# A change to a kernel

A Trainium2 kernel in Tile for eight cores. Each change is traced through the code before it is run; then its result is given, and at the end why.

## The inputs

From the reference program:

~~~python
kernel_name = 'mk_metaformer_d1_conv_nhwc1024_r4_d81d26'
~~~

The reference program's inputs, by name, type and shape, before any split over the cores:

~~~text
x: bfloat16 [1, 64, 32, 256]
L0_conv_pairs: bfloat16 [1, 32, 32, 32]
L0_conv_ln_m_g: bfloat16 [64]
L0_conv_ln_m_b: bfloat16 [64]
L0_conv_ln_p_g: bfloat16 [32]
L0_conv_ln_p_b: bfloat16 [32]
L0_conv_Wq: bfloat16 [64, 64]
L0_conv_Wk: bfloat16 [64, 64]
L0_conv_Wv: bfloat16 [64, 64]
L0_conv_Wg: bfloat16 [64, 64]
L0_conv_bg: bfloat16 [64]
L0_conv_Wb: bfloat16 [32, 8]
L0_conv_Wo: bfloat16 [64, 64]
L0_conv_bo: bfloat16 [64]
L0_ffn_router_w: bfloat16 [256, 8]
L0_ffn_router_b: bfloat16 [8]
L0_ffn_gate_w: bfloat16 [8, 256, 512]
L0_ffn_gate_b: bfloat16 [8, 512]
L0_ffn_up_w: bfloat16 [8, 256, 512]
L0_ffn_up_b: bfloat16 [8, 512]
L0_ffn_down_w: bfloat16 [8, 512, 256]
L0_ffn_down_b: bfloat16 [8, 256]
~~~

## The kernel

This version passes the check below.

~~~python
import numpy as np
import ml_dtypes
from concourse import mybir
import concourse.bass as bass
from concourse.libnrt import PhysicalAddress
from concourse.replica_groups import get_dma_mask_from_physical, logical_to_physical_core_id
F = mybir.dt.float32
B = mybir.dt.bfloat16
H = mybir.dt.float16
ACT = mybir.ActivationFunctionType
ALU = mybir.AluOpType
AX = mybir.AxisListType
G8 = [list(range(8))]
def input_shard_spec():
    return {"x": (None, None, None, ("core_a", "core_b", "hbm"))}
def _consts():
    p = np.arange(128)
    eye = np.eye(128)
    bd64 = (p[:, None] // 64 == p[None, :] // 64).astype(np.float64)
    c1 = eye - bd64 / 64
    j1 = bd64 / 64
    ct = eye - 1.0 / 256
    jn = -np.ones((128, 128)) / 256
    jp = np.ones((128, 128)) / 256
    irep = ((p[:, None] >= 64) & (p[:, None] % 32 == p[None, :] % 32)
            & ((p[:, None] // 32) % 2 == (p[None, :] // 32) % 2)).astype(np.float64)
    onesbd = (p[:, None] // 32 == np.arange(32)[None, :] // 8).astype(np.float64)
    nsel = np.zeros((128, 4, 4, 32))
    for q in range(4):
        for h4 in range(4):
            nsel[q * 4 + h4, q, h4, :] = -1.0
    nsel = nsel.reshape(128, 512)
    wbm = (p[:, None] // 32 == np.arange(32)[None, :] // 8).astype(np.float64)
    lm = nsel
    rm = np.tile(irep, (1, 4))
    chn = np.concatenate([eye, lm, rm], axis=1).astype(np.float16)
    epsc = np.zeros((128, 1))
    left = 1e-5
    for i in range(3):
        epsc[i] = float(ml_dtypes.bfloat16(left))
        left -= float(epsc[i, 0])
    one = np.ones((128, 1))
    cb = np.concatenate([c1, j1, ct, jn, jp, eye, irep, onesbd, wbm, epsc, one], axis=1)
    offs = {}
    o = 0
    for n, w in (("c1", 128), ("j1", 128), ("ct", 128), ("jn", 128), ("jp", 128), ("eye", 128),
                 ("irep", 128), ("onesbd", 32), ("wbm", 32), ("epsc", 1), ("one", 1)):
        offs[n] = (o, w)
        o += w
    pair = np.concatenate([(p[:, None] % 2 == w2) * (p[:, None] // 2 == p[None, :] % 64) / 256.0 for w2 in range(2)], axis=1)
    mk = ((p[:, None] % 32) // 8 == np.arange(4)[None, :]).astype(np.float64)
    mv = (p[:, None] // 32 == np.arange(4)[None, :]) / np.sqrt(8.0)
    ms = (p[:, None] // 64 == np.arange(2)[None, :]).astype(np.float64)
    eps = np.tile(np.array([[1e-6, 1e-5]]), (128, 1))
    cf = np.concatenate([pair, mk, mv, ms, eps], axis=1).astype(np.float32)
    return cb.astype(ml_dtypes.bfloat16), offs, cf, chn
def kernel(tc, ins, outs):
    nc = tc.nc
    x = ins["x"][0]
    I = {k.replace("L0_conv_", "").replace("L0_ffn_", ""): v for k, v in ins.items()}
    out = outs[0][0]
    cbn, offs, cfn, chn = _consts()
    cbd = nc.inline_tensor(cbn, name="cb_const")
    cfd = nc.inline_tensor(cfn, name="cf_const")
    chd = nc.inline_tensor(chn, name="ch_const")
    ET = mybir.EngineType
    with tc.sbuf_pool(name="sb", bufs=1) as sb, tc.sbuf_pool(name="wk", bufs=3) as wk, \
            tc.manual_schedule(engines={ET.PE, ET.Activation, ET.DVE}):
        n_ps = [0]
        pool_a = tc.psum_pool(name="psa", bufs=8)
        psp = pool_a.__enter__()
        BUFS = {"b": 8}
        def bank(shape=(128, 512), dt=F, tag="b"):
            n_ps[0] += 1
            return psp.tile(list(shape), dt, name=f"ps{n_ps[0]}", tag=tag, bufs=BUFS[tag])
        def T(name, shape, dt=B):
            return sb.tile(list(shape), dt, name=name)
        xin = T("xin", [128, 1024])
        xf = x.rearrange("h w l -> h (w l)")
        zz = T("zz", [128, 512])
        nc.vector.memset(zz[:], 0.0)
        xs = T("xs", [128, 16, 32])
        nc.sync.dma_start(out=xs[:].rearrange("p w l -> p (w l)"), in_=bass.AP(xf.tensor, xf.offset, [[512, 128], [1, 512]]))
        nc.sync.dma_start(out=xin[:, 0:1008], in_=bass.AP(xf.tensor, xf.offset, [[16, 2], [1024, 64], [1, 1008]]))
        nc.scalar.preload_act_table_set("natural_log_exp_and_others")
        xv = xin[:].rearrange("p (w l) -> p w l", l=32)[:, :, 0:16]
        cf = T("cf", [128, cfn.shape[1]], F)
        cb = T("cb", [128, cbn.shape[1]])
        prs = T("prs", [128, 8, 32])
        nc.sync.dma_start(out=prs[:].rearrange("p a c -> p (a c)"),
                          in_=I["pairs"][0].rearrange("i (q a) c -> (i q) (a c)", q=4))
        nc.sync.dma_start(out=cb[:], in_=cbd[:, :])
        nc.sync.dma_start(out=cf[:], in_=cfd[:, :])
        vec = T("vec", [128, 4])
        for k, n in enumerate(("ln_m_g", "ln_m_b", "bg")):
            nc.sync.dma_start(out=vec[:, k:k + 1],
                                in_=I[n][:].unsqueeze(0).unsqueeze(2).broadcast_to([2, 64, 1]))
        def C(n):
            o, w = offs[n]
            return cb[:, o:o + w]
        pairm = (cf[:, 0:128], cf[:, 128:256])
        mk = cf[:, 256:260]
        mv = cf[:, 260:264]
        ms = cf[:, 264:266]
        eps6 = cf[:, 266:267]
        eps5 = cf[:, 267:268]
        def dup(w):
            return w[:, :].unsqueeze(0).broadcast_to([2, 64, 64])
        wall = T("wall", [128, 4, 64])
        wv = T("wv", [128, 64])
        for k, n in enumerate(("Wq", "Wk", "Wg")):
            nc.sync.dma_start(out=wall[:, k, :], in_=dup(I[n]))
        nc.sync.dma_start(out=wv[:], in_=dup(I["Wv"]))
        nc.sync.dma_start(out=wall[:, 3, :], in_=dup(I["Wo"]))
        ch = T("ch", [128, chn.shape[1]], H)
        nc.sync.dma_start(out=ch[:], in_=chd[:, :])
        eyeh = ch[:, 0:128]
        lmh = ch[:, 128:640]
        rmh = ch[:, 640:1152].rearrange("p (b n) -> p b n", b=4)
        pgb = T("pgb", [128, 2, 32])
        nc.gpsimd.dma_start(out=pgb[:, 0, :], in_=I["ln_p_g"][:].unsqueeze(0).broadcast_to([128, 32]))
        nc.gpsimd.dma_start(out=pgb[:, 1, :], in_=I["ln_p_b"][:].unsqueeze(0).broadcast_to([128, 32]))
        wbt = T("wbt", [128, 8])
        nc.gpsimd.dma_start(out=wbt[:], in_=I["Wb"][:, :].unsqueeze(0).broadcast_to([4, 32, 8]))
        bobc = T("bobc", [1, 64])
        nc.sync.dma_start(out=bobc[:], in_=I["bo"][:].unsqueeze(0))
        rb = T("rb", [128, 8])
        nc.sync.dma_start(out=rb[:], in_=I["router_b"][:].unsqueeze(0).broadcast_to([128, 8]))
        rw = T("rw", [128, 2, 8])
        gub = T("gub", [64, 128])
        dbt = T("dbt", [8, 256])
        for s in range(2):
            nc.sync.dma_start(out=rw[:, s, :],
                              in_=I["router_w"].rearrange("(r s p) e -> s r p e", r=8, s=2, p=16)[s])
        nc.sync.dma_start(out=gub[0:32, :], in_=I["gate_b"].rearrange("e (t p) -> (e t) p", p=128))
        nc.sync.dma_start(out=gub[32:64, :], in_=I["up_b"].rearrange("e (t p) -> (e t) p", p=128))
        nc.sync.dma_start(out=dbt[:], in_=I["down_b"][:, :])
        gw, uw, dw = [], [], []
        def load_expert(e, after=None):
            ld = []
            g_ = wk.tile([128, 2, 512], B, name="gw", bufs=8)
            u_ = wk.tile([128, 2, 512], B, name="uw", bufs=8)
            d_ = wk.tile([128, 4, 256], B, name="dw", bufs=8)
            for t_, n in ((g_, "gate_w"), (u_, "up_w")):
                src = I[n][e].rearrange("(r s p) i -> s r p i", r=8, s=2, p=16)
                for s in range(2):
                    ld.append(nc.sync.dma_start(out=t_[:, s, :], in_=src[s]))
            ld.append(nc.sync.dma_start(out=d_[:], in_=I["down_w"][e].rearrange("(t p) d -> p t d", p=128)))
            if after is not None:
                for i in ld:
                    tc.add_manual_dep(i.ins, after, mybir.DependencyInfo(
                        mybir.DependencyClass.Sync, mybir.DependencyReason.DATA), reason="behind the exchange")
            gw.append(g_)
            uw.append(u_)
            dw.append(d_)
        for e in range(4):
            load_expert(e)
        wvm = T("wvm", [128, 4, 2, 2, 4, 8])
        mx = T("mx", [128, 4, 128], H)
        ya = [T(f"ya{t}", [128, 7, 256]) for t in range(2)]
        bias = T("bias", [128, 4, 32], H)
        for t in range(2):
            nc.vector.memset(ya[t][:], 0.0)
        st = T("st", [128, 2, 16], F)
        sq = T("sq", [128, 16, 32], F)
        sta = T("sta", [128, 8, 32], F)
        nc.scalar.activation(sq[:], xs[:], ACT.Square)
        nc.vector.tensor_reduce(st[:, 0, :], xs[:], axis=AX.X, op=ALU.add)
        nc.vector.tensor_reduce(st[:, 1, :], sq[:], axis=AX.X, op=ALU.add)
        with tc.collective(replica_groups=G8, shared_outs=[sta[:]], sems=1, stream="st") as cc:
            (recv,) = cc.sems
            inc = cc.remote_dma_broadcast_einops(sta[:], st[:].rearrange("p a w -> p (a w)"),
                                                 remote_sem=recv, repeat="R p f -> S p R f")
            cc.wait_inc(recv, inc, acquire=[sta[:]])
        wps_ = bank()
        def warm(n, N=512):
            for _ in range(n):
                nc.tensor.matmul(wps_[:, 0:N], lhsT=zz[:, 0:128], rhs=zz[:, 0:N], start=True, stop=True,
                                 skip_group_check=True)
        warm(11)
        xcb = T("xcb", [128, 2, 2, 8, 16])
        for f in range(2):
            nc.scalar.copy(xcb[:, f].rearrange("p b a l -> p a b l"),
                           xv[:, f * 16:f * 16 + 16, :].rearrange("p (a b) l -> p a b l", b=2))
        pst = T("pst", [128, 4, 8], F)
        psq = T("psq", [128, 8, 32], F)
        pxc = T("pxc", [128, 8, 32], F)
        pxn = T("pxn", [128, 8, 32], H)
        nc.vector.tensor_reduce(pst[:, 0, :], prs[:], axis=AX.X, op=ALU.add)
        nc.vector.tensor_scalar_mul(pst[:, 0, :], pst[:, 0, :], 1.0 / 32)
        nc.vector.tensor_tensor(pxc[:], prs[:], pst[:, 0, :].unsqueeze(2).broadcast_to([128, 8, 32]), ALU.subtract)
        nc.scalar.activation(psq[:], pxc[:], ACT.Square)
        nc.vector.memset(wvm[:], 0.0)
        nc.vector.memset(bias[:], 0.0)
        vecf = T("vecf", [128, 4], F)
        nc.scalar.copy(vecf[:, 0:2], vec[:, 0:2])
        nc.scalar.activation(vecf[:, 2:3], vec[:, 2:3], ACT.Copy, scale=-1.0)
        sts = T("sts", [128, 32], F)
        nc.vector.tensor_reduce(sts[:], sta[:].rearrange("p r f -> p f r"), axis=AX.X, op=ALU.add)
        nc.vector.tensor_reduce(pst[:, 1, :], psq[:], axis=AX.X, op=ALU.add)
        mps = bank((128, 64))
        for w2 in range(2):
            nc.tensor.matmul(mps[:].rearrange("p (a s w) -> p s a w", a=2, s=2)[:, w2], lhsT=pairm[w2],
                             rhs=sts[:].rearrange("p (a w) -> p a w", a=2), start=True, stop=True,
                             skip_group_check=True)
        warm(5)
        m2 = T("m2", [128, 32], F)
        var = T("var", [128, 32], F)
        rst = T("rst", [128, 32], F)
        nc.scalar.activation(m2[:], mps[:, 0:32], ACT.Square)
        nc.vector.tensor_sub(var[:], mps[:, 32:64], m2[:])
        nc.scalar.activation(pst[:, 2, :], pst[:, 1, :], ACT.Ln, bias=eps5, scale=1.0 / 32)
        nc.scalar.activation(pst[:, 3, :], pst[:, 2, :], ACT.Exp, scale=-0.5)
        nc.gpsimd.tensor_tensor(pxc[:], pxc[:], pst[:, 3, :].unsqueeze(2).broadcast_to([128, 8, 32]), ALU.mult)
        nc.gpsimd.tensor_tensor(pxc[:], pxc[:], pgb[:, 0:1, :].broadcast_to([128, 8, 32]), ALU.mult)
        nc.gpsimd.tensor_tensor(pxn[:], pxc[:], pgb[:, 1:2, :].broadcast_to([128, 8, 32]), ALU.add)
        nc.scalar.activation(var[:], var[:], ACT.Ln, bias=eps6)
        nc.scalar.activation(rst[:], var[:], ACT.Exp, scale=-0.5)
        xc = T("xc", [128, 32, 16], F)
        xn = T("xn", [128, 32, 16], H)
        nc.vector.tensor_tensor(xc[:], xv, mps[:, 0:32].unsqueeze(2).broadcast_to([128, 32, 16]), ALU.subtract)
        for l0 in (0, 8):
            nc.vector.tensor_tensor(xn[:, :, l0:l0 + 8], xc[:, :, l0:l0 + 8], rst[:].unsqueeze(2).broadcast_to([128, 32, 8]),
                                    ALU.mult)
        wbb = T("wbb", [128, 4, 8])
        nc.vector.tensor_tensor(wbb[:], wbt[:].unsqueeze(1).broadcast_to([128, 4, 8]),
                                C("wbm").rearrange("p (a h) -> p a h", h=8), ALU.mult)
        nc.vector.memset(mx[:], 0.0)
        bdq = T("bdq", [128, 3, 2, 64], H)
        bdb = T("bdb", [128, 3, 2, 64], H)
        bdw = T("bdw", [128, 2, 64])
        for s in range(2):
            nc.vector.tensor_scalar(bdq[:, :, s, :], wall[:, 0:3], ms[:, s:s + 1], vecf[:, 0:1], ALU.mult, ALU.mult)
        for s in range(2):
            nc.gpsimd.tensor_scalar(bdb[:, :, s, :], wall[:, 0:3], ms[:, s:s + 1], vecf[:, 1:2], ALU.mult, ALU.mult)
        for s in range(2):
            for h4 in range(4):
                nc.vector.tensor_copy(wvm[s * 64:s * 64 + 64, h4, s, :, h4, :],
                                      wv[s * 64:s * 64 + 64].rearrange("p (a h d) -> p a h d", a=2, h=4)[:, :, h4, :])
        xnf = xn[:].rearrange("p w l -> p l w")
        ptp = bank((128, 2, 128), H)
        bps = bank((128, 4, 2, 32))
        HL = (slice(0, 8), slice(8, 16))
        cps = [bank((128, 8, 32)) for _ in HL]
        vps = [bank((128, 8, 32)) for _ in HL]
        ysq = T("ysq", [128, 16, 32], H)
        def eps_mm(out, n):
            nc.tensor.matmul(out, lhsT=C("epsc").broadcast_to([128, 128]), rhs=C("one").broadcast_to([128, n]),
                             start=True, stop=False, skip_group_check=True)
        for k in range(2):
            eps_mm(vps[k][:].rearrange("p l w -> p (l w)"), 256)
        for k, sl in enumerate(HL):
            nc.tensor.matmul(cps[k][:], lhsT=C("c1"), rhs=xnf[:, sl], start=True, stop=True)
            nc.scalar.activation(ysq[:, sl], cps[k][:], ACT.Square)
        for k, sl in enumerate(HL):
            nc.tensor.matmul(vps[k][:], lhsT=C("j1"), rhs=ysq[:, sl], start=False, stop=True, skip_group_check=True)
        def BD(k):
            return bdq[:, k].rearrange("p s h -> p (s h)")
        kps, qps = bank((128, 16, 32)), bank((128, 16, 32))
        VB = [bank((128, 4, 128)) for _ in range(4)]
        gps = bank()
        def WV(h4):
            return wvm[:, h4].rearrange("p s a h d -> p (s a h d)")
        gpv = gps[:].rearrange("p (l n) -> p l n", n=32)
        PROJ = ((0, qps), (1, kps), (2, gpv))
        for k, p_ in PROJ:
            nc.tensor.matmul(p_[:, :], lhsT=bdb[:, k].rearrange("p s h -> p (s h)"),
                             rhs=C("one").unsqueeze(2).broadcast_to([128, 16, 32]), start=True, stop=False, skip_group_check=True)
        for jj in range(2):
            nc.tensor.transpose(ptp[:, jj, :], pxn[:, jj * 4:jj * 4 + 4, :].rearrange("p a c -> p (a c)"), eyeh)
        rs = T("rs", [128, 16, 32], F)
        y1 = T("y1", [128, 16, 32], H)
        y = T("y", [128, 16, 32], H)
        for k, sl in enumerate(HL):
            nc.scalar.activation(vps[k][:], vps[k][:], ACT.Ln)
        for k, sl in enumerate(HL):
            nc.scalar.activation(rs[:, sl], vps[k][:], ACT.Exp, scale=-0.5)
            nc.vector.tensor_tensor(y1[:, sl], cps[k][:], rs[:, sl], ALU.mult)
        for sl in HL:
            for k, p_ in PROJ[0:2]:
                nc.tensor.matmul(p_[:, sl], lhsT=BD(k), rhs=y1[:, sl], start=False, stop=True, skip_group_check=True)
        for sl in HL:
            nc.tensor.matmul(gpv[:, sl], lhsT=BD(2), rhs=y1[:, sl], start=False, stop=True, skip_group_check=True)
        ptT = T("ptT", [128, 2, 128], H)
        nc.vector.tensor_copy(ptT[:], ptp[:])
        nc.vector.tensor_scalar(y[:], y1[:], vecf[:, 0:1], vecf[:, 1:2], ALU.mult, ALU.add)
        for q in range(4):
            for jj in range(2):
                nc.tensor.matmul(bps[0:32, q, jj, :],
                                 lhsT=ptT[:, jj, :].rearrange("p (i q) -> p q i", q=4)[:, q, :],
                                 rhs=wbb[:].rearrange("p a h -> p (a h)"), start=True, stop=True)
        for s in range(2):
            nc.scalar.activation(bdw[:, s, :], wall[:, 3], ACT.Copy, scale=ms[:, s:s + 1])
        qs = T("qs", [128, 16, 32], H)
        kt = T("kt", [128, 16, 32], H)
        kbd = T("kbd", [128, 16, 4, 32], H)
        qbd = T("qbd", [128, 16, 4, 32], H)
        u = T("u", [128, 512], F)
        nc.vector.tensor_copy(qs[:], qps[:])
        nc.scalar.copy(kt[:], kps[:])
        for g in range(2):
            nc.vector.tensor_scalar(qbd[:, :, g, :], qs[:], mv[:, g:g + 1], None, ALU.mult)
        bpv = bps[0:32].rearrange("p q j (a h) -> p (q j a) h", h=8)
        for hh in range(2):
            nc.scalar.copy(bias[64 + hh * 32:96 + hh * 32], bpv[:, :, hh * 4:hh * 4 + 4].rearrange("p m h -> p h m"))
        biasf = bias[:].rearrange("p h m -> p (h m)")
        nc.gpsimd.tensor_copy(lmh[64:128].rearrange("p (l f) -> p l f", l=4),
                              biasf[64:128].unsqueeze(1).broadcast_to([64, 4, 128]))
        nc.scalar.activation(qbd[:, :, 2, :], qs[:], ACT.Copy, scale=mv[:, 2:3])
        nc.gpsimd.tensor_scalar(qbd[:, :, 3, :], qs[:], mv[:, 3:4], None, ALU.mult)
        for h4 in range(4):
            nc.vector.tensor_scalar(kbd[:, :, h4, :], kt[:], mk[:, h4:h4 + 1], None, ALU.mult)
        vbd = T("vbd", [128, 16, 128], H)
        def v_mm(b):
            for l4 in range(4):
                for h4 in range(4):
                    nc.tensor.matmul(VB[b][h4 * 32:h4 * 32 + 32, l4, :], lhsT=y[:, b * 4 + l4, :], rhs=WV(h4),
                                     start=(l4 == 0), stop=True, skip_group_check=True, tile_position=(0, h4 * 32))
        def v_out(b):
            nc.scalar.copy(vbd[:, b * 4:b * 4 + 4, :], VB[b][:])
        def KB(l):
            return kbd[:, l].rearrange("p h m -> p (h m)")
        def QB(l):
            return qbd[:, l].rearrange("p g n -> p (g n)")
        SB, TB = [None] * 4, [None] * 4
        def s_bias(b):
            SB[b] = bank((128, 4, 128))
            nc.tensor.matmul(SB[b][:], lhsT=C("irep"), rhs=biasf.unsqueeze(1).broadcast_to([128, 4, 128]),
                             start=True, stop=False, skip_group_check=True)
        def s_mm(b):
            for l4 in range(4):
                nc.tensor.matmul(SB[b][:, l4, :], lhsT=QB(b * 4 + l4), rhs=KB(b * 4 + l4),
                                 start=False, stop=True, skip_group_check=True)
        def s_max(b):
            nc.vector.tensor_reduce(mx[:, b, 0:16], SB[b][:].rearrange("p l (h m) -> p (l h) m", m=32), axis=AX.X, op=ALU.max)
        def t_mm(b):
            if TB[b] is None:
                TB[b] = bank((128, 4, 128))
            for l4 in range(4):
                nc.tensor.matmul(TB[b][:, l4, :], lhsT=KB(b * 4 + l4), rhs=QB(b * 4 + l4),
                                 start=(l4 == 0), stop=False, skip_group_check=True)
        E = T("E", [128, 16, 4, 32], H)
        def mx_T(b):
            nc.tensor.transpose(mtp[:, b, :], mx[:, b, :], eyeh)
            (nc.vector.tensor_copy if b >= 2 else nc.scalar.copy)(rmh[0:16, b, :], mtp[0:16, b, :])
        def t_exp(b):
            for l4 in range(4):
                nc.tensor.matmul(TB[b][:, l4, :], lhsT=lmh[:, l4 * 128:l4 * 128 + 128],
                                 rhs=rmh[:, b, :], start=False, stop=True, skip_group_check=True)
            nc.scalar.activation(E[:, b * 4:b * 4 + 4].rearrange("p l g n -> p l (g n)"), TB[b][:], ACT.Exp)
        def av(b):
            bk, o = AV[b]
            n = 8 if b == 1 else 4
            for g in range(4 if b else 0):
                nc.tensor.matmul(bk[g * 32:g * 32 + 32, 0, o + 4 - n:o + 4, :],
                                 lhsT=C("onesbd"), rhs=E[:, b * 4 + 4 - n:b * 4 + 4, g, :], start=True, stop=True,
                                 skip_group_check=True, tile_position=(0, g * 32))
            for l in range(4):
                for g in range(4):
                    nc.tensor.matmul(bk[g * 32:g * 32 + 32, 1, o + l, :],
                                     lhsT=vbd[:, b * 4 + l, g * 32:g * 32 + 32],
                                     rhs=E[:, b * 4 + l, g, :], start=True, stop=True,
                                     skip_group_check=True, tile_position=(0, g * 32))
        for b in range(4):
            v_mm(b)
        for b in range(3):
            s_bias(b)
        for b in range(4):
            v_out(b)
        nc.scalar.activation(u[:], gps[:], ACT.Exp, bias=vecf[:, 2:3], scale=-1.0)
        for b in range(3):
            s_mm(b)
        s_bias(3)
        s_mm(3)
        TB[0], TB[1], TB[2], TB[3] = [bank((128, 4, 128)) for _ in range(4)]
        mtp = bank((128, 4, 128), H)
        PARTS = ((0, 2), (2, 3), (3, 4))
        avb = [bank((128, 2, 4 * (b1 - b0), 32)) for b0, b1 in PARTS]
        AV = [(avb[0], 0), (avb[0], 4), (avb[1], 0), (avb[2], 0)]
        s_max(0)
        s_max(1)
        mx_T(0)
        s_max(2)
        t_mm(0)
        t_mm(1)
        mx_T(1)
        t_exp(0)
        s_max(3)
        t_mm(2)
        mx_T(2)
        t_exp(1)
        t_mm(3)
        mx_T(3)
        t_exp(2)
        av(0)
        t_exp(3)
        nc.vector.tensor_scalar(u[:], u[:], 1e18, None, ALU.min)
        av(1)
        av(2)
        av(3)
        wps = [bank((128, 8, 2, 2, 8)) for _ in range(2)]
        def wo(f, b):
            return wps[f][:, :, :, b, :].rearrange("p S s h -> p s S h")
        wps_ = bank()
        for f in range(2):
            nc.tensor.matmul(wps[f][:].rearrange("p S s b h -> p (s b) S h"), lhsT=C("eye")[0:1, 0:1].broadcast_to([1, 128]),
                             rhs=bobc[:].rearrange("p (S h) -> p S h", h=8).unsqueeze(1).broadcast_to([1, 4, 8, 8]), start=True, stop=False, skip_group_check=True)
        for w4 in range(4):
            nc.tensor.matmul(wo(w4 // 2, w4 % 2), lhsT=xcb[:, w4 // 2, w4 % 2].rearrange("p w l -> p (w l)"),
                             rhs=C("eye").rearrange("p (s S h) -> p s S h", s=2, S=8), start=False, stop=False, skip_group_check=True)
        wc = T("wc", [128, 2, 2, 256], H)
        def centre(a):
            ps_ = bank((128, 2, 256))
            for s in range(2):
                for s2 in range(2):
                    nc.tensor.matmul(ps_[:, s], lhsT=C("ct") if s == s2 else C("jn"), rhs=(gw, uw)[a][0][:, s2, 0:256],
                                     start=(s2 == 0), stop=(s2 == 1))
            return ps_
        wcp = [centre(0)]
        gbp = bank((128, 64), B)
        nc.tensor.transpose(gbp[:], gub[:], C("eye")[0:64, 0:64])
        gbs = T("gbs", [128, 2, 8, 4], F)
        rden = T("rden", [128, 16, 32], F)
        rl = T("rl", [128, 16, 32], F)
        uv = u[:].rearrange("p (l n) -> p l n", n=32)
        def den(k):
            sl = slice(PARTS[k][0] * 4, PARTS[k][1] * 4)
            nc.vector.scalar_tensor_tensor(rden[:, sl], uv[:, sl], 1.0, avb[k][:, 0], ALU.add, ALU.mult)
        def ln(k):
            sl = slice(PARTS[k][0] * 4, PARTS[k][1] * 4)
            nc.scalar.activation(rl[:, sl], rden[:, sl], ACT.Ln)
        def inv(k):
            sl = slice(PARTS[k][0] * 4, PARTS[k][1] * 4)
            nc.scalar.activation(rl[:, sl], rl[:, sl], ACT.Exp, scale=-1.0)
        den(0)
        den(1)
        ln(0)
        ln(1)
        inv(0)
        inv(1)
        den(2)
        ln(2)
        inv(2)
        at = [T(f"at{f}", [128, 2, 8, 16], H) for f in range(2)]
        x1s = [T(f"x1s{f}", [128, 8, 32], H) for f in range(2)]
        x1r = [T(f"x1r{f}", [128, 8, 2, 16], H) for f in range(2)]
        x1T = T("x1T", [128, 2, 256], H)
        def hv(a, f):
            return a[:, :, f * 16:f * 16 + 16].rearrange("p l (a b) -> p l a b", b=2)
        def mul(k, f):
            sl = slice(PARTS[k][0] * 4, PARTS[k][1] * 4)
            nc.vector.tensor_tensor(at[f][:].rearrange("p b a l -> p l a b")[:, sl], hv(avb[k][:, 1], f),
                                    hv(rl[:, sl], f), ALU.mult)
        for k in range(2):
            for f in range(2):
                mul(k, f)
        for f in range(2):
            mul(2, f)
            for w2 in range(2):
                nc.tensor.matmul(wo(f, w2), lhsT=at[f][:, w2].rearrange("p w l -> p (w l)"),
                                 rhs=bdw[:].rearrange("p s (S h) -> p s S h", h=8), start=False, stop=(w2 == 1), skip_group_check=True)
        nc.scalar.copy(wc[:, 0], wcp[0][:])
        nc.vector.tensor_copy(gbs[:].rearrange("p a e t -> p (a e t)"), gbp[:])
        wcp.append(centre(1))
        warm(1)
        for f in range(2):
            cp = nc.vector.tensor_copy if f == 1 else nc.scalar.copy
            cp(x1s[f][:].rearrange("p S j -> p (S j)"), wps[f][:].rearrange("p S s b h -> p (S s b h)"))
            with tc.collective(replica_groups=G8, shared_outs=[x1r[f][:]], sems=1, stream=f"a2a{f}") as cc:
                (recv,) = cc.sems
                inc = cc.remote_dma_broadcast_einops(
                    x1r[f][:].rearrange("p a s b -> p a (s b)"), x1s[f][:], remote_sem=recv,
                    rearrange="R (a l) S b -> S (R l) a b", sizes={"a": 8, "l": 16, "b": 32})
                cc.wait_inc(recv, inc, acquire=[x1r[f][:]])
        nc.scalar.copy(wc[:, 1], wcp[1][:])
        pool_a.__exit__(None, None, None)
        pool_b = tc.psum_pool(name="psb", bufs=1)
        psp = pool_b.__enter__()
        BUFS = {"b": 5, "y": 3}
        for f in range(2):
            for s in range(2):
                nc.gpsimd.tensor_copy(x1T[:, s].rearrange("p (h w) -> p w h", h=8)[:, f * 16:f * 16 + 16],
                                      x1r[f][:, :, s].rearrange("p a (b h) -> p a b h", h=8))
        xT = T("xT", [128, 2, 256], H)
        tsq = T("tsq", [128, 2, 2, 128], H)
        trs = T("trs", [128, 2, 128], F)
        tps = [bank((128, 2, 128)) for f in range(2)]
        tv = [bank((128, 128), F, "y") for f in range(2)]
        GU0 = [None, None]
        def raw(f, a_):
            for a in a_:
                if f == 0:
                    GU0[a] = bank((128, 2, 2, 128))
                for k in range(2):
                    for s in range(2):
                        nc.tensor.matmul(GU0[a][:, k, f].rearrange("p (a b) -> p a b", a=8),
                                         lhsT=wc[:, a, s, k * 128:k * 128 + 128], rhs=x1r[f][:, :, s, :],
                                         start=(s == 0), stop=(s == 1))
        def var(f):
            for s in range(2):
                nc.tensor.matmul(tv[f][:], lhsT=C("jp"), rhs=tsq[:, f, s, :], start=False, stop=(s == 1), skip_group_check=True)
        for f in range(2):
            for s in range(2):
                for s2 in range(2):
                    nc.tensor.matmul(tps[f][:, s, :].rearrange("p (a b) -> p a b", a=8), lhsT=C("ct") if s == s2 else C("jn"),
                                     rhs=x1r[f][:, :, s2, :], start=(s2 == 0), stop=(s2 == 1))
            gate = nc.scalar.activation(tsq[:, f], tps[f][:], ACT.Square)
        for e in range(4, 8):
            load_expert(e, gate.ins.name)
        for f in range(2):
            eps_mm(tv[f][:], 128)
        raw(0, (0,))
        var(0)
        var(1)
        raw(0, (1,))
        raw(1, (0, 1))
        ips = bank((128, 2, 256), F, "y")
        for t in range(2):
            for s in range(2):
                nc.tensor.matmul(ips[:, t, :].rearrange("p (r s l) -> p s r l", s=2, l=16)[:, s],
                                 lhsT=x1T[:, s, t * 128:t * 128 + 128],
                                 rhs=C("eye").rearrange("p (r l) -> p r l", r=8),
                                 start=(t == 0 and s == 0), stop=False, skip_group_check=True)
        for f in range(2):
            nc.scalar.activation(tv[f][:], tv[f][:], ACT.Ln)
        for f in range(2):
            nc.scalar.activation(trs[:, f], tv[f][:], ACT.Exp, scale=-0.5)
            nc.vector.tensor_tensor(xT[:].rearrange("p s (h w) -> p s w h", h=8)[:, :, f * 16:f * 16 + 16],
                                    tps[f][:].rearrange("p s (w h) -> p s w h", h=8),
                                    trs[:, f:f + 1, :].broadcast_to([128, 2, 128]).rearrange("p s (w h) -> p s w h", h=8),
                                    ALU.mult)
        nc.scalar.preload_act_table_set("silu_and_others")
        acc = T("acc", [128, 2, 256], F)
        PART = ((0, 0, 256), (1, 0, 256))
        yo = [T(f"yo{j}", [128, c1 - c0]) for j, (t, c0, c1) in enumerate(PART)]
        wt = T("wt", [128, 2, 8], F)
        lg = T("lg", [128, 2, 8], F)
        m8 = T("m8", [128, 2, 8], F)
        ge = T("ge", [128, 2, 2, 8], F)
        th = T("th", [128, 2, 4], F)
        wtb = T("wtb", [128, 2, 8])
        wtT = T("wtT", [8, 2, 128])
        def router_logits():
            lps = bank((128, 2, 8), F, "y")
            for t in range(2):
                for s in range(2):
                    nc.tensor.matmul(lps[:, t, :], lhsT=xT[:, s, t * 128:t * 128 + 128], rhs=rw[:, s, :],
                                     start=(s == 0), stop=(s == 1))
            nc.vector.tensor_tensor(lg[:], lps[:], rb[:].unsqueeze(1).broadcast_to([128, 2, 8]), ALU.add)
            for t in range(2):
                nc.vector.max(m8[:, t, :], lg[:, t, :])
            nc.vector.tensor_sub(th[:, :, 0:1], m8[:, :, 0:1], m8[:, :, 1:2])
            for k in range(2):
                nc.vector.tensor_tensor(ge[:, k], lg[:], m8[:, :, k:k + 1].broadcast_to([128, 2, 8]), ALU.is_ge)
        def router_weights():
            nc.scalar.activation(th[:, :, 1:2], th[:, :, 0:1], ACT.Tanh, scale=0.5)
            nc.vector.tensor_scalar(th[:, :, 2:3], th[:, :, 1:2], -0.5, 0.5, ALU.mult, ALU.add)
            nc.vector.tensor_tensor(ge[:, 0], ge[:, 0], th[:, :, 1:2].broadcast_to([128, 2, 8]), ALU.mult)
            nc.vector.tensor_tensor(ge[:, 0], ge[:, 0], th[:, :, 2:3].broadcast_to([128, 2, 8]), ALU.add)
            nc.vector.tensor_tensor(wt[:], ge[:, 0], ge[:, 1], ALU.mult)
            nc.vector.tensor_copy(wtb[:], wt[:])
        def gate_up(e):
            h_ = wk.tile([128, 4, 256], B, name="ht", bufs=8)
            sg = wk.tile([128, 4, 256], B, name="sg")
            for b in range(2):
                early = e == 0 and b == 0
                if early:
                    sc = T("sc", [128, 2, 2, 256], F)
                    for a in range(2):
                        nc.vector.tensor_tensor(sc[:, a], GU0[a][:].rearrange("p k f n -> p k (f n)"),
                                                trs[:].rearrange("p f n -> p (f n)").unsqueeze(1).broadcast_to([128, 2, 256]),
                                                ALU.mult)
                    gp, up = sc[:, 0], sc[:, 1]
                else:
                    gp = bank((128, 2, 256))
                    up = bank((128, 2, 256))
                    def hw(a, f):
                        return a.rearrange("p (h w) -> p h w", h=8)[:, :, f * 16:f * 16 + 16]
                    for f in ((0, 1) if e == 0 else (None,)):
                        for w_, p_ in ((gw, gp), (uw, up)):
                            for k in range(2):
                                it = b * 2 + k
                                for s in range(2):
                                    o_, i_ = p_[:, k, :], xT[:, s, :]
                                    if f is not None:
                                        o_, i_ = hw(o_, f), hw(i_, f)
                                    nc.tensor.matmul(o_, lhsT=w_[e][:, s, it * 128:it * 128 + 128], rhs=i_,
                                                     start=(s == 0), stop=(s == 1))
                for k in range(2):
                    it = b * 2 + k
                    nc.scalar.activation(sg[:, it, :], gp[:, k, :], ACT.Silu, bias=gbs[:, 0, e, it:it + 1])
                    if early:
                        nc.vector.scalar_tensor_tensor(h_[:, it, :].rearrange("p (h w) -> p w h", h=8),
                                                       up[:, k, :].rearrange("p (w h) -> p w h", h=8),
                                                       gbs[:, 1, e, it:it + 1],
                                                       sg[:, it, :].rearrange("p (w h) -> p w h", h=8), ALU.add, ALU.mult)
                    else:
                        nc.vector.scalar_tensor_tensor(h_[:, it, :], up[:, k, :], gbs[:, 1, e, it:it + 1], sg[:, it, :],
                                                       ALU.add, ALU.mult)
                if e == 1:
                    router_logits() if b == 0 else router_weights()
                if e == 3:
                    base_a() if b == 0 else base_b()
            return h_
        def down(e, j):
            t, c0, c1 = PART[j]
            yp = bank((128, c1 - c0), F, "y")
            for it in range(4):
                nc.tensor.matmul(yp[:], lhsT=ht[e][:, it, t * 128:t * 128 + 128], rhs=dw[e][:, it, c0:c1],
                                 start=(it == 0), stop=(it == 3))
            nc.vector.scalar_tensor_tensor(yo[j][:] if e == 7 else acc[:, t, c0:c1], yp[:], wt[:, t, e:e + 1],
                                           acc[:, t, c0:c1], ALU.mult, ALU.add)
        def base_a():
            wtp = bank((8, 2, 128), B, "y")
            for t in range(2):
                nc.tensor.transpose(wtp[:, t, :], wtb[:, t, :], C("eye"))
            nc.scalar.copy(wtT[:], wtp[:])
        def base_b():
            for t in range(2):
                nc.tensor.matmul(ips[:, t, :], lhsT=wtT[:, t, :], rhs=dbt[:], start=False, stop=(t == 1),
                                 skip_group_check=True)
            nc.scalar.copy(acc[:], ips[:])
        ht = []
        for e in range(8):
            ht.append(gate_up(e))
            if e >= 3:
                down(e - 3, 0)
            if e >= 5:
                down(e - 5, 1)
        down(5, 0)
        down(3, 1)
        down(6, 0)
        down(4, 1)
        down(7, 0)
        ov = out.rearrange("(r t q) w c -> t (q w) r c", r=8, t=2)
        def store(j):
            nc.scalar.dma_start(out=ov[j][:, 0:1, :], in_=yo[j][:].unsqueeze(1))
            nc.sync.dma_start(out=ov[j][:, 1:8, :], in_=ya[j][:])
        for e in range(5, 8):
            down(e, 1)
        with tc.collective(replica_groups=G8, shared_outs=[ya[0][:], ya[1][:]], sems=2, stream="out") as cc:
            recv = cc.sems
            for j in range(2):
                for arm in tc.SwitchCoreId([ET.Pool], n=128):
                    r = arm.logical % 8
                    def phys(k):
                        return logical_to_physical_core_id(arm.logical - r + k, arm.node_id_4)
                    if r == 0:
                        total = sum(bin(get_dma_mask_from_physical(phys(k), phys(0))).count("1") for k in range(1, 8))
                        if j == 0:
                            cc.wait_entry_barrier(synchronizes=[ya[0][:], ya[1][:]])
                        cc.wait_inc(recv[j], total, acquire=[ya[j][:]])
                    elif j == 0:
                        to = PhysicalAddress.from_phys(phys(0), node_id=arm.node_id_4)
                        for k in range(2):
                            cc.remote_dma(ya[k][:, r - 1, :], yo[k][:], remote_sem=recv[k], pid=to.pnc,
                                          routing_id=to.rid, dma_engine_mask=get_dma_mask_from_physical(phys(r), phys(0)))
                store(j)
        pool_b.__exit__(None, None, None)
~~~

## The check

Each version is built for the chip and then run in the instruction-level simulator with its race detector on. The run must end, and the outputs must be finite and agree with the reference within bounds. A version can fail by a data race, a semaphore race, a deadlock, NaN or inf, wrong values, a read of memory that it has not written, or a refusal by the build. The simulator fills memory that was never written with NaN and refuses most reads of bytes that still belong to an earlier tile. Tile gives a tile its slot at its first write; tiles of one tag take their slots in the order in which the code first writes them, while other ready work may be reordered; a deadlock over slots is found when the kernel is built.

## Change 1, to the kernel above

~~~diff
--- before.py
+++ after.py
@@ -214,8 +214,7 @@
         nc.gpsimd.tensor_tensor(pxc[:], pxc[:], pst[:, 3, :].unsqueeze(2).broadcast_to([128, 8, 32]), ALU.mult)
         nc.gpsimd.tensor_tensor(pxc[:], pxc[:], pgb[:, 0:1, :].broadcast_to([128, 8, 32]), ALU.mult)
         nc.gpsimd.tensor_tensor(pxn[:], pxc[:], pgb[:, 1:2, :].broadcast_to([128, 8, 32]), ALU.add)
-        nc.scalar.activation(var[:], var[:], ACT.Ln, bias=eps6)
-        nc.scalar.activation(rst[:], var[:], ACT.Exp, scale=-0.5)
+        nc.gpsimd.tensor_scalar(rst[:], var[:], 1e-6, -0.5, ALU.add, ALU.pow)
         xc = T("xc", [128, 32, 16], F)
         xn = T("xn", [128, 32, 16], H)
         nc.vector.tensor_tensor(xc[:], xv, mps[:, 0:32].unsqueeze(2).broadcast_to([128, 32, 16]), ALU.subtract)
~~~

### Trace

1. The diff has one hunk. Two ScalarE activations are removed: `var = Ln(var + eps6)` in place, and `rst = Exp(-0.5 * var)`. One GpSimd instruction is added: `nc.gpsimd.tensor_scalar(rst[:], var[:], 1e-6, -0.5, ALU.add, ALU.pow)`. Buffers touched: `var` and `rst`, both SBUF, `[128, 32]`, F. No PSUM bank, semaphore, pool tag or index changes.

2. Algebra. The old pair gives exp(-0.5·ln(var + 1e-6)) = (var + 1e-6)^-0.5. The new line adds 1e-6 and then raises to -0.5, with op0 = add and op1 = pow, in the order `(in op0 s1) op1 s2`. The same order appears in `nc.vector.tensor_scalar(th[:, :, 2:3], th[:, :, 1:2], -0.5, 0.5, ALU.mult, ALU.add)`, which forms -0.5·t + 0.5. The constant in `eps` is `[[1e-6, 1e-5]]`, and `eps6 = cf[:, 266:267]` is column 0: pair 256 + mk 4 + mv 4 + ms 2 = 266. So 1e-6 matches.

3. Who writes `var` before the new read? `nc.vector.tensor_sub(var[:], mps[:, 32:64], m2[:])` on VectorE writes all 128x32. GpSimd reads it afterwards across engines; the tile framework tracks the read-after-write and emits the wait. `manual_schedule(engines={ET.PE, ET.Activation, ET.DVE})` names PE, ACT and DVE; Pool is outside that set, so does Pool keep its dependencies? The neighbouring lines `nc.gpsimd.tensor_tensor(pxc[:], pxc[:], pst[:, 3, :]...)` already read a ScalarE product on Pool, so cross-engine tracking into Pool is in use. The read is tracked like any tile access.

4. Is `var` used later under its old logarithm value? The next `var` name is `def var(f)`, a function rebinding the Python name much later, after pool_b. No line between reads the tile `var[:]`. `eps6` becomes unused, which is harmless; `eps5` still serves `pst[:, 2, :]`.

5. Who reads `rst`? `nc.vector.tensor_tensor(xn[:, :, l0:l0 + 8], xc[...], rst[:].unsqueeze(2)..., ALU.mult)` for l0 = 0 and 8, on VectorE. It now waits for Pool rather than ScalarE. Could this close a cycle? Pool ahead holds three pxc/pxn operations needing `pst[:, 3]` (ScalarE, earlier in order), `pxc` (VectorE, earlier) and `pgb` (DMA). VectorE before the xn multiplies holds `tensor_sub(var...)` and the xc subtraction, neither waiting on Pool's later work. ScalarE proceeds to `ysq` work after cps, which needs xn. Every wait points back to earlier text, so no cycle forms, even if Pool is reordered.

6. Legality of the engine and memory. GpSimd cannot access PSUM; `var` and `rst` are both SBUF tiles from `T`, so that restriction is met. `tensor_scalar` on gpsimd exists with pointer scalars: `nc.gpsimd.tensor_scalar(bdb..., ms..., vecf..., ALU.mult, ALU.mult)`, and with an immediate in `qbd[:, :, 3, :]`. Is `ALU.pow` accepted on Pool with an immediate? No other printed line uses pow; the Trainium skill does not say. A refusal would need a rule that no line or page shows. Output dtype F, input F, so no low-precision accumulation.

7. Shared port. Pool and VectorE contend for the port pair, which the Trainium skill's SBUF page describes as an exclusive lock held for an instruction; that costs time and not correctness. Consecutive Pool instructions: the new one reads `var`, not pxc, and each core serves its own partitions, so no cross-core read arises.

8. Numerical domain. pow of a negative base would be NaN. Base = E[x²] − mean² + 1e-6 over a pair of 64-partition sums with 256 terms folded in; for drawn float32 input the variance is of order one, far above rounding. The old Ln had the same domain requirement: Ln of a negative also fails. Thus no new NaN source. A direct power differs from ln followed by exp by a relative error near 1e-5 or less, and `xn` is stored in H with about 5e-4 rounding, so the difference vanishes.

9. Removed waits and table loads. The removed ScalarE pair also carried the wait on `var` for ScalarE; nothing on ScalarE later reads `var` or `rst`. The set "natural_log_exp_and_others" stays needed by the Ln and Exp of `pst`. `rst` has one first write, now Pool, with bufs=1, and no slot reuse.

10. Weighing: data flow, ordering, domain and memory all hold. The riskiest new access is Pool's read of `var`, closed by the tracked write in `nc.vector.tensor_sub(var[:], mps[:, 32:64], m2[:])`. The residual doubt is whether the build takes pow on this engine; nothing printed refuses it. The forecast is a pass.

Verdict before the run: it passes the check (chance of passing: 81 in 100).

### Result

The version was refused by the build.

~~~text
AssertionError: tensor_scalar on nc.gpsimd: op0=add and op1=pow must each be one of bypass, add, subtract, mult, max, min, is_equal, is_gt, is_ge, is_le, is_lt, the Pool engine's TENSOR_SCALAR op set (neuron-cc: NCC_IXCG966 "Instruction engine check failed (Pool)"; a bit-vector op pair is a Vector-engine-only form there, NCC_IBIR766). not_equal and the bit-vector ops run on nc.vector.tensor_scalar; divide, pow, mod and abs_max on neither engine's tensor_scalar
~~~

## Why change 1 failed

Another version passed the same check. Against the failing version:

~~~diff
--- before.py
+++ after.py
@@ -79,6 +79,8 @@
         xf = x.rearrange("h w l -> h (w l)")
         zz = T("zz", [128, 512])
         nc.vector.memset(zz[:], 0.0)
+        mhalf = T("mhalf", [128, 32], F)
+        nc.vector.memset(mhalf[:], -0.5)
         xs = T("xs", [128, 16, 32])
         nc.sync.dma_start(out=xs[:].rearrange("p w l -> p (w l)"), in_=bass.AP(xf.tensor, xf.offset, [[512, 128], [1, 512]]))
         nc.sync.dma_start(out=xin[:, 0:1008], in_=bass.AP(xf.tensor, xf.offset, [[16, 2], [1024, 64], [1, 1008]]))
@@ -208,13 +210,13 @@
         var = T("var", [128, 32], F)
         rst = T("rst", [128, 32], F)
         nc.scalar.activation(m2[:], mps[:, 0:32], ACT.Square)
-        nc.vector.tensor_sub(var[:], mps[:, 32:64], m2[:])
+        nc.vector.scalar_tensor_tensor(var[:], mps[:, 32:64], 1e-6, m2[:], ALU.add, ALU.subtract)
         nc.scalar.activation(pst[:, 2, :], pst[:, 1, :], ACT.Ln, bias=eps5, scale=1.0 / 32)
         nc.scalar.activation(pst[:, 3, :], pst[:, 2, :], ACT.Exp, scale=-0.5)
         nc.gpsimd.tensor_tensor(pxc[:], pxc[:], pst[:, 3, :].unsqueeze(2).broadcast_to([128, 8, 32]), ALU.mult)
         nc.gpsimd.tensor_tensor(pxc[:], pxc[:], pgb[:, 0:1, :].broadcast_to([128, 8, 32]), ALU.mult)
         nc.gpsimd.tensor_tensor(pxn[:], pxc[:], pgb[:, 1:2, :].broadcast_to([128, 8, 32]), ALU.add)
-        nc.gpsimd.tensor_scalar(rst[:], var[:], 1e-6, -0.5, ALU.add, ALU.pow)
+        nc.gpsimd.tensor_tensor(rst[:], var[:], mhalf[:], ALU.pow)
         xc = T("xc", [128, 32, 16], F)
         xn = T("xn", [128, 32, 16], H)
         nc.vector.tensor_tensor(xc[:], xv, mps[:, 0:32].unsqueeze(2).broadcast_to([128, 32, 16]), ALU.subtract)
~~~

The added line `nc.gpsimd.tensor_scalar(rst[:], var[:], 1e-6, -0.5, ALU.add, ALU.pow)` carries op1 = pow. The message gives the rule: on `nc.gpsimd`, both ops of a `tensor_scalar` must be one of bypass, add, subtract, mult, max, min and five comparisons. `add` is in that list and `pow` is not, so an assertion ends the build at this instruction. Values, shapes and ordering play no part. The message adds that `pow` runs on neither engine's `tensor_scalar`, so moving the same line to `nc.vector` would not help.

The repair cures it. `nc.gpsimd.tensor_tensor(rst[:], var[:], mhalf[:], ALU.pow)` uses another instruction form, which the build accepted. That form takes two tensors and no immediates, so the exponent becomes the tile `mhalf`, filled by `nc.vector.memset(mhalf[:], -0.5)`. The 1e-6 moves into `scalar_tensor_tensor(var[:], mps[:, 32:64], 1e-6, m2[:], ALU.add, ALU.subtract)`, which forms (E[x²] + 1e-6) − m2. That instruction has a single PSUM tensor input, `mps`, since `m2` is in SBUF. The result is still (variance + 1e-6)^−0.5.

On a chip. The build refuses this version, so no program exists and nothing reaches a chip.

The trace in hindsight. Step 6 reached the right place and left it open. It asked "Is `ALU.pow` accepted on Pool with an immediate?", found no other use of pow and no page on it, then treated the lack of a refusal as permission. Step 10 repeated this: "nothing printed refuses it". The support offered, the `bdb` and `qbd[:, :, 3, :]` lines, shows only that Pool's `tensor_scalar` accepts `mult`; legality goes by the op together with the engine and the instruction form. Nor does `qbd[:, :, 3, :]` show an immediate, as step 6 says: its scalar `mv[:, 3:4]` is a `[P, 1]` pointer scalar. What was visible beforehand is that pow occurs nowhere in the passing kernel, whose Pool `tensor_scalar` calls use `mult` alone and which obtains each −0.5 power through Ln and Exp. That made `pow` the least proven part of the change (`add`, too, has no printed use in Pool's `tensor_scalar`, though the message allows it), though the printed code could not prove a refusal without the checker's op list.

Step 8's "relative error near 1e-5 or less" has no printed source for pow; the Trainium skill's ScalarE page gives up to 165 ULP for exp, measured over [1,2). Its "pair of 64-partition sums" is also wrong, without effect on the result: each column of `pairm` has one nonzero row, so the matmul picks one partition, whose sum over 256 terms it scales by 1/256.

To carry over. When a change puts an ALU op on an engine's instruction form that the kernel uses nowhere else, treat that op and form as unproven: here Pool's `tensor_scalar` refuses `pow`, while its `tensor_tensor` took it.
